# Graph message passing over two edge types with residual and row normalisation

A Trainium2 kernel in raw Bass, and a series of changes to it. Each change is traced through the code, then its result is given.

Edges of the first nodes are handled densely: DVE turns edge keys into one-hot operands, PE's `build` counts edges into PSUM, ACT's `evacuate` copies the counts to `cnt`, and `apply` multiplies them with a high and low split of `x`. Edges of the remaining nodes are handled in pairs of groups: Pool gathers source rows into 20 `rows` slots, PE's `gather_sums` reduces them, ACT's `take_sums` copies the sums, and DVE adds them into sliding windows. One list of steps drives PE, ACT and DVE, and the small transposes and unit outputs share the PSUM buffer `misc` as numbered jobs under `misc_full` and `misc_free`. Finished units go through the weights, a rectified residual and a row normalisation, and SP stores them. Semaphores with absolute counts order the engines, and a slow general path follows if the summed degrees do not equal the edge count.

## The inputs

The reference program's inputs, by name, type and shape:

~~~text
x: float32 [12500, 128]
src: int32 [400000]
dst: int32 [400000]
edge_type_2: int32 [400000]
L0_gnn_W_data: float32 [128, 128]
L0_gnn_b_data: float32 [128]
L0_gnn_W_control: float32 [128, 128]
L0_gnn_b_control: float32 [128]
L0_gnn_W_self: float32 [128, 128]
L0_gnn_b_self: float32 [128]
~~~

## The kernel

This version passes the check below. Parts that the changes do not touch are left out, as marked.

~~~python
from collections import namedtuple
from contextlib import ExitStack
import numpy as np
import concourse.bass as bass
from concourse import mybir
F32 = mybir.dt.float32
F32R = mybir.dt.float32r
BF16 = mybir.dt.bfloat16
F16 = mybir.dt.float16
I32 = mybir.dt.int32
ALU = mybir.AluOpType
ACT = mybir.ActivationFunctionType
AX = mybir.AxisListType
P = 128
D = 128
GT = 5
WIN = 32
EPS = 1e-5
WIDE = 512
BLOCK = 64
BLOCKS = 98
DENSE = BLOCK * BLOCKS
GATHER_0 = 1555
EPOCH = 8
EPOCH_NODES = 4 * 2 * GT * EPOCH
MARGIN = 64
SPAN = EPOCH_NODES + 2 * MARGIN + WIN
WIN_0 = 4 * GATHER_0 - MARGIN
KEY_TILES = 1605
EW = 64
SLOTS = 20
ROW = 2 * D
AHEAD = 2
BUILD_AT = 0
APPLY_AT = BUILD_AT + 4
PORTIONS = (6, 12, 12, 12, 7)
XB = 7
FIRST_X = 6
XS = 7
DKCH = 15
FIFTH = (0, 0, 1, 1, 2, 2, 3, 3, 4, 4)
Unit = namedtuple("Unit", "n0 r turn out dense buf c0")
def gnn_resnorm(nc, x, src, dst, etype, w_data, b_data, w_ctrl, b_ctrl, w_self, b_self, out):
    N, _ = x.shape
    E, = src.shape
    TILES = E // P
    GROUPS = (TILES - GATHER_0) // GT
    PAIRS = GROUPS // 2
    EPOCHS = -(-PAIRS // EPOCH)
    BATCHES = BLOCKS * 8
    KGROUPS = -(-BLOCKS // 4)
    XBLOCKS = -(-N // P)
    HALF = XBLOCKS // 2
    XCH = XBLOCKS // XB
    XLAST = N - (XBLOCKS - 1) * P
    KCOLS = KEY_TILES // DKCH
    LISTS = [min(P, GROUPS - b * P) for b in range(-(-GROUPS // P))]
    assert (TILES - GATHER_0) % (2 * GT) == 0 and BLOCKS % 2 == 0 and XBLOCKS % XB == 0 and DENSE > WIN_0
    assert KEY_TILES % DKCH == 0 and SLOTS == AHEAD * 2 * GT and sum(PORTIONS) == HALF
    gather_step = [(BATCHES + APPLY_AT) * r // PAIRS for r in range(PAIRS)]
    taken = set()
    def place(s):
        while s in taken:
            s += 1
        taken.add(s)
        return s
    sum_step = [place(s + 1) for s in gather_step]
    key_step = {g: place(32 * g - 6) for g in range(1, KGROUPS)}
    ptr_step = {g: place(8 if g == 1 else 32 * (g - 1)) for g in range(1, KGROUPS)}
    block_step = [place(APPLY_AT + 8 * k + 10) for k in range(BLOCKS)]
    assert all(b == a + 1 for a, b in zip(gather_step, sum_step))
    wanted = []
    for u in range(BLOCKS // 2):
        t = block_step[2 * u + 1] + 4
        wanted.append((t, Unit(P * u, P, t, t + 1, True, u % 2, 0)))
    for e in range(EPOCHS):
        base = WIN_0 + EPOCH_NODES * e
        n0 = max(base, DENSE)
        n1 = N if e == EPOCHS - 1 else base + EPOCH_NODES
        k = -(-(n1 - n0) // P)
        cut = [n0 + (n1 - n0) * i // k for i in range(k + 1)]
        end = sum_step[min(EPOCH * (e + 1), PAIRS) - 1]
        for i in range(k):
            t, o = ((9, 10), (11, 15), (19, 23))[i]
            wanted.append((end + t, Unit(cut[i], cut[i + 1] - cut[i], end + t, end + o, False, e % 2, cut[i] - base)))
    tail_wanted = [w for w in wanted if w[1].n0 == DENSE - P or w[0] >= sum_step[-1] + 5 and not w[1].dense]
    ends = [w[1] for w in tail_wanted]
    TAIL = len(ends)
    assert TAIL == 4 and ends[0].dense and not any(v.dense for v in ends[1:])
    units = []
    for s, v in sorted((w for w in wanted if w not in tail_wanted), key=lambda w: w[1].out):
        s = place(max(s, units[-1].turn + 1 if units else 0))
        units.append(v._replace(turn=s, out=place(max(s + 1, v.out, units[-1].out + 1 if units else 0))))
    assert all(b.turn > a.out for a, b in zip(units, units[2:]))
    UNITS = len(units)
    turn_at = {v.turn: i for i, v in enumerate(units)}
    out_at = {v.out: i for i, v in enumerate(units)}
    assert len(turn_at) == UNITS and len(out_at) == UNITS
    for v in units:
        if not v.dense:
            e = (v.n0 - WIN_0) // EPOCH_NODES
            assert e + 2 >= EPOCHS or v.out + 2 < sum_step[EPOCH * (e + 2) - 1]
        else:
            u = v.n0 // P
            assert v.out < block_step[min(2 * u + 4, BLOCKS - 1)]
    TURN_END = BATCHES + 3
    STEPS = max(taken) + 4
    gather_at = {s: r for r, s in enumerate(gather_step)}
    sums_at = {s: r for r, s in enumerate(sum_step)}.get
    keys_at = {s: g for g, s in key_step.items()}.get
    ptr_at = {s: g for g, s in ptr_step.items()}.get
    block_turn_at = {s: k for k, s in enumerate(block_step)}.get
    hot_at = {gather_step[r - 2] + 2: r for r in range(2, PAIRS)}
    epoch_at = {sum_step[EPOCH * (e + 1) - 1] + 1: e for e in range(EPOCHS - 1)}
    key_round = {min(r for r in range(PAIRS) if gather_step[r] >= s + (12 if g == 1 else 16)): g
                 for g, s in ptr_step.items()}
    def posted_at(s):
        k, r = divmod(s - APPLY_AT - 8, 8)
        return k if r == 0 and 0 <= k < BLOCKS else None
    def batch_at(s):
        n = s - BUILD_AT
        return n if 0 <= n < BATCHES else None
    def split_at(s):
        return [c for c in (FIRST_X + 2 * s, FIRST_X + 2 * s + 1) if c < XCH]
    def dkeys_at(s):
        return s - 3 if 3 < s < DKCH + 3 else None
    job, jobs = {}, 2
    for s in range(STEPS):
        here = [k for k, f in (("keys", keys_at), ("ptr", ptr_at), ("sums", sums_at),
                               ("block", block_turn_at), ("turn", turn_at.get), ("out", out_at.get))
                if f(s) is not None]
        assert len(here) <= 1, (s, here)
        if here:
            job[s] = jobs
            jobs += 1
    JOBS = jobs
    def key_job(g):
        return 1 if g == 0 else job[key_step[g]]
    def ptr_job(g):
        return 0 if g == 0 else job[ptr_step[g]]
    ctx = ExitStack()
    with ctx:
        def sb(name, shape, dt=F32):
            return ctx.enter_context(nc.sbuf_tensor(name, shape, dt))
        def under(name, shape):
            with nc.sbuf_tensor(name, shape, F32) as t:
                return t
        def sem(name):
            return ctx.enter_context(nc.semaphore(name))
        def psum(name, cols=WIDE):
            return ctx.enter_context(nc.psum_tensor(name, [P, cols], F32))
        key_dram = nc.dram_tensor("key_dram", [KEY_TILES * P * 3 // (3 * EW), 3 * EW], F32).ap()
        key0_dram = nc.dram_tensor("key0_dram", [KCOLS * P * 3 // (3 * EW), 3 * EW], F32).ap()
# ... lines 154 to 156 left out
        cnt = sb("cnt", [P, 2, HALF, P], F32R)
        acc = sb("acc", [P, 2, 2, SPAN])
        acc_deg = sb("acc_deg", [P, 2, SPAN])
        rows = sb("rows", [P, SLOTS, D + 1])
        hot = sb("hot", [P, 2, 2 * GT, 2 * WIN])
        hot_p = sb("hot_p", [P, 16, P, 2], BF16)
        hot_q = sb("hot_q", [P, 12, 2 * HALF, 2], BF16)
# ... lines 164 to 222 left out
        def region(b0, nb, dt):
            return x2_raw[:, b0:b0 + nb, :].rearrange("p b c -> p (b c)").bitcast(dt)
        L = GT * P
# ... lines 226 to 228 left out
        SLOTS_E = EPOCHS * 2 * EPOCH
        low_all = region(58, 6, I32)[0:1, GROUPS:GROUPS + SLOTS_E]
        low_i = low_all[:, 0:GROUPS]
        O = GROUPS + SLOTS_E
        base_f = region(58, 6, F32)[0:1, O:O + GROUPS]
        w_nat = region(58, 6, F32)[:, O + GROUPS:O + GROUPS + 3 * D].rearrange("p (k d) -> p k d", d=D)
        K = KCOLS
# ... lines 236 to 243 left out
        LW = 256
# ... lines 245 to 258 left out
        HOT = slice(0, 2 * WIN)
        TABLES = slice(2 * WIN, 2 * WIN + P + 2 * XBLOCKS)
# ... lines 261 to 344 left out
        LATE_UNITS = -(-N // P)
        WINDOWS = -(-N // LW)
        assert WINDOWS * LW == XBLOCKS * P
        def late_rows(u):
            return min(P, N - u * P)
        @block.sync
        def _(sp):
            def load_lists(b):
                for k, view in enumerate((src_g, dst_g, typ_g)):
                    sp.dma_start(list_i[b][k][0:LISTS[b], :], view[b * P:b * P + LISTS[b], :]
                                 ).then_inc(lists_loaded[b], 16)
            def load_window(g):
                w0 = max(0, BLOCK * g - 32)
                sp.dma_start(win_i[:, 0:P], dst_v[w0:w0 + P, :]).then_inc(win_loaded[g % 2], 16)
                sp.dma_start(win_i[:, P:P + 1], dst_v[w0 + 1:w0 + 1 + P, 0:1], allow_slow_non_contiguous=True
                             ).then_inc(win_loaded[g % 2], 16)
# ... lines 361 to 368 left out
            def load_unit(i, n0, r):
                sp.dma_start(x_u[0:r, i % 3, :], x[n0:n0 + r, :]).then_inc(xu_loaded[i % 3], 16)
            def store_unit(i, n0, r):
                sp.wait_ge(out_ready, i + 1)
                sp.dma_start(out[n0:n0 + r, :], y_sb[0:r, i % 2, :]).then_inc(out_written[i % 2], 16)
            def load_dkeys(c):
                for k, view in enumerate((src_k, dst_k, typ_k)):
                    sp.dma_start(dk_in[c % 2][k], view[c, :, :]).then_inc(dkeys_loaded[c % 2], 16)
            def store_dkeys(c):
                sp.wait_ge(dkeys_ready, c + 1)
                if c == 0:
                    sp.dma_start(key0_flat, dk_f).then_inc(dkeys_written, 16)
                sp.dma_start(key_flat[c, :, :], dk_f).then_inc(dkeys_written, 16)
# ... lines 382 to 413 left out
            for s in range(STEPS):
                g = ptr_at(s + 2)
                if g is not None and g + 1 < KGROUPS:
                    sp.wait_ge(win_taken, g + 1)
                    load_window(g + 1)
# ... lines 419 to 424 left out
                if s == TURN_END - 24:
                    sp.wait_ge(ptr_ready, KGROUPS)
                    sp.wait_ge(keys_ready, KGROUPS)
                    for j, v in enumerate(ends):
                        sp.dma_start(end_x[0:v.r, j, :], x[v.n0:v.n0 + v.r, :]).then_inc(end_loaded, 16)
            def store_end(j):
                v = ends[j]
                sp.dma_start(out[v.n0:v.n0 + v.r, :], end_out[0:v.r, j, :]).then_inc(end_written, 16)
# ... lines 433 to 438 left out
            sp.wait_ge(flag_ready, 1)
            general = sp.value_load(flag[0:1, 0:1], min_val=0, max_val=1)
            with sp.If(general > 0):
                for k, b in enumerate((b_data, b_ctrl)):
# ... lines 443 to 461 left out
        def _(pool):
            pool.memset(ident[:, :], 0.0).then_inc(ident_zero, 1)
            pool.iota(part_i[:, 0:1], pattern=[[0, 1]], base=0, channel_multiplier=1).then_inc(iota_done, 1)
            pool.wait_ge(ident_zero, 1)
            pool.affine_select(out=ident[:, :], in_=ident[:, :], compare_op=ALU.not_equal, fill=1.0, base=0,
                               pattern=[[-1, P]], channel_multiplier=1).then_inc(ident_ready, 1)
            pool.iota(hot_i, pattern=[[1, 2], [2, WIN]], base=0, channel_multiplier=0
                      ).then_inc(iota_done, 1)
            pool.iota(low_all, pattern=[[EPOCH_NODES, EPOCHS], [0, 2 * EPOCH]], base=WIN_0,
                      channel_multiplier=0).then_inc(iota_done, 1)
            pool.iota(iota_q, pattern=[[HALF, 2], [XBLOCKS, 2], [1, HALF]], base=1, channel_multiplier=0
                      ).then_inc(iota_done, 1)
            pool.iota(iota_p, pattern=[[1, P]], base=0, channel_multiplier=0).then_inc(iota_done, 1)
            pool.iota(iota_i, pattern=[[4, 2], [8, 32], [1, 4]], base=0, channel_multiplier=0
                      ).then_inc(iota_done, 1)
            def gather_keys(g):
                pool.wait_ge(ptr_ready, g + 1)
                if g < 2:
                    pool.wait_ge(dkeys_written, 16 * (DKCH + 1 if g else 2))
                for h in range(2):
                    pool.indirect_dma_start(
                        out=key_raw[:, h, :], out_offset=None, in_=key_dram if g else key0_dram,
                        in_offset=bass.IndirectOffsetOnAxis(ap=key_at[:, h:h + 1], axis=1),
                    ).then_inc(keys_gathered, 16)
            pool.wait_ge(rows_ready, 1)
            for ps in range(PAIRS):
                if ps == 0:
                    pool.wait_ge(lists_stored, 2)
                if ps * 2 % P == 0 and ps > 0:
                    pool.wait_ge(lists_stored, 2 * (ps * 2 // P + 1))
                if ps >= AHEAD:
                    pool.wait_ge(rows_used, ps - AHEAD + 1)
                for i in range(2 * GT):
                    if ps >= AHEAD and i and FIFTH[i] != FIFTH[i - 1]:
                        n = gather_step[ps - AHEAD] + FIFTH[i]
                        if n < BATCHES:
                            pool.wait_ge(built, 2 * (n + 1))
                    slot = (2 * GT * ps + i) % SLOTS
                    col = (2 * ps + i % 2) * GT + i // 2
                    pool.indirect_dma_start(
                        out=rows[:, slot, 0:D], out_offset=None, in_=x,
                        in_offset=bass.IndirectOffsetOnAxis(ap=src_t[:, col:col + 1], axis=0),
                    ).then_inc(gathered[slot], 16)
                    if ps == 0 and i == 5:
                        gather_keys(0)
                if ps in key_round:
                    gather_keys(key_round[ps])
            pool.wait_ge(flag_ready, 1)
            general = pool.value_load(flag[0:1, 0:1], min_val=0, max_val=1)
            with pool.If(general > 0):
                pool.iota(iota_late, pattern=[[1, LW]], base=0, channel_multiplier=0).then_inc(iota_done, 1)
                with pool.Fori(0, TILES) as t:
                    pool.wait_ge(late_loaded, (t + 1) * 48)
# ... lines 515 to 520 left out
        def _(pe):
# ... lines 522 to 545 left out
            for b in range(1, len(LISTS)):
                turn_lists(b)
            def gather_sums(ps):
                pe.wait_ge(hot_ready, ps + 1)
                if ps:
                    pe.wait_ge(sg_ready, ps)
                for i in range(2 * GT):
                    g, j = i % 2, i // 2
                    slot = (2 * GT * ps + i) % SLOTS
                    pe.wait_ge(gathered[slot], 16 * (ps // AHEAD + 1))
                    part, st = slice(64 * g, 64 * g + 64), g * GT + j
                    last = pe.matmul(sum_ps[part, 0:D + 1], hot[:, ps % 2, st, :], rows[:, slot, 0:D + 1],
                                     start=(j == 0), stop=(j == GT - 1))
                last.then_inc(rows_used, 1)
            def build(n):
                q4 = n % 4
                pe.wait_ge(onehot_ready, n + 1)
                for z in range(2):
                    if 2 * n + z >= 2:
                        pe.wait_ge(evacuated, 2 * n + z - 1)
                    if n == 0:
                        pe.wait_ge(lists_stored, 2 * len(LISTS))
                    for j in range(4 * z, 4 * z + 4):
                        pair, r = divmod(j, 2)
                        for h in range(2):
                            part = slice(64 * h, 64 * h + 64)
                            o = WIDE * h + 2 * HALF * (j % 4)
                            last = pe.matmul(build_ps[z][:, o:o + 2 * HALF], hot_p[part, 4 * q4 + pair, :, r],
                                             hot_q[part, 4 * (n % 3) + pair, :, r], start=True, stop=True)
                    last.then_inc(built, 1)
            def apply(y, c):
                k, half = divmod(y, 2)
                if c == 0:
                    pe.wait_ge(evacuated, 8 * (y + 1))
                    if half == 0 and k:
                        pe.wait_ge(posted, k)
                    if y == 0:
                        pe.wait_ge(wt_ready, 1)
                b0, b1 = sum(PORTIONS[:c]), sum(PORTIONS[:c + 1])
                if k == 0:
                    pe.wait_ge(x2_ready, -(-(half * HALF + b1) // XB))
                for i in range(b0, b1):
                    b = half * HALF + i
                    last = pe.matmul(apply_ps[:, 0:ROW + 2], cnt[:, half, i, :], x2[:, b, :],
                                     start=(b == 0), stop=(b == XBLOCKS - 1))
                if c == 4:
                    last.then_inc(applied, 1)
            def turn_sums(ps):
                pe.wait_ge(sg_ready, ps + 1)
                pe.matmul(misc[0:2, P:P + 64], zg[:, ps % 2, :], picks[:, 0, :], start=True, stop=True)
                pe.transpose(misc[:, 0:P], sg[:, ps % 2, 0:D], ident[:, :]).then_inc(misc_full, 1)
            def turn_block(k):
                pe.wait_ge(posted, k + 1)
                pe.matmul(misc[0:2, P:P + 64], zd[:, :], picks[:, 1, :], start=True, stop=True)
                pe.transpose(misc[:, 0:P], sd[:, :], ident[:, :]).then_inc(misc_full, 1)
            def turn_keys(g):
                pe.wait_ge(keys_ready, g + 1)
                pe.transpose(misc[:, 0:P], key_n[:, 0, :, :].rearrange("p h e -> p (h e)"), ident[:, :])
                pe.transpose(misc[:, P:2 * P], key_n[:, 1, :, :].rearrange("p h e -> p (h e)"), ident[:, :]
                             ).then_inc(misc_full, 1)
            def turn_x(i):
                v = units[i]
                pe.wait_ge(xu_loaded[i % 3], 16 * (i // 3 + 1))
                pe.transpose(misc[:, 0:v.r], x_u[0:v.r, i % 3, :], ident[0:v.r, 0:v.r]).then_inc(misc_full, 1)
# ... lines 610 to 616 left out
            def unit_out(i):
                v = units[i]
                pe.wait_ge(wt_ready, 1)
                if v.dense:
                    sums = [fin[:, v.buf, t, 0:v.r] for t in range(2)]
                    deg = fin_deg[:, v.buf, 0:v.r]
                else:
                    sums = [acc[:, v.buf, t, v.c0:v.c0 + v.r] for t in range(2)]
                    deg = acc_deg[:, v.buf, v.c0:v.c0 + v.r]
                o = misc[0:v.r, 0:D]
                pe.matmul(o, x_t[:, i % 2, 0:v.r], w_t[:, 0, :], start=True, stop=False)
                pe.matmul(o, sums[0], w_t[:, 1, :], start=False, stop=False)
                pe.matmul(o, sums[1], w_t[:, 2, :], start=False, stop=False)
                pe.matmul(o, deg, bias3[:, :], start=False, stop=True).then_inc(misc_full, 1)
            pe.wait_ge(misc_free, 1)
            turn_keys(0)
            for s in range(STEPS):
                y, c = divmod(s - APPLY_AT, 4)
                if c == 0 and 0 < y <= 2 * BLOCKS:
                    apply(y - 1, 4)
                if batch_at(s) is not None:
                    build(batch_at(s))
                if s in gather_at:
                    gather_sums(gather_at[s])
                if s in job:
                    pe.wait_ge(misc_free, job[s])
                if keys_at(s) is not None:
                    turn_keys(keys_at(s))
                if ptr_at(s) is not None:
                    starts_to_rows(ptr_at(s))
                if s == TURN_END:
                    turn_ends()
                if sums_at(s) is not None:
                    turn_sums(sums_at(s))
                if block_turn_at(s) is not None:
                    turn_block(block_turn_at(s))
                if s in turn_at:
                    turn_x(turn_at[s])
                if s in out_at:
                    unit_out(out_at[s])
                if 0 <= y < 2 * BLOCKS:
                    apply(y, c)
            for j, v in enumerate(ends):
                if j == 0:
                    pe.wait_ge(end_xt_ready, 1)
                    pe.wait_ge(misc_free, job[block_step[BLOCKS - 1]] + 1)
                    sums, deg = [fin[:, v.buf, t, :] for t in range(2)], fin_deg[:, v.buf, :]
                    assert v.r == P
                else:
                    pe.wait_ge(misc_free, JOBS)
                    sums = [acc[:, v.buf, t, v.c0:v.c0 + v.r] for t in range(2)]
                    deg = acc_deg[:, v.buf, v.c0:v.c0 + v.r]
                o = end_ps[j][0:v.r, :]
                pe.matmul(o, end_xt[:, j, 0:v.r], w_t[:, 0, :], start=True, stop=False)
                pe.matmul(o, sums[0], w_t[:, 1, :], start=False, stop=False)
                pe.matmul(o, sums[1], w_t[:, 2, :], start=False, stop=False)
# ... lines 673 to 676 left out
            pe.wait_ge(flag_ready, 1)
            general = pe.value_load(flag[0:1, 0:1], min_val=0, max_val=1)
            with pe.If(general > 0):
                with pe.Fori(0, TILES) as t:
# ... lines 681 to 703 left out
        def _(act):
# ... lines 705 to 712 left out
            def split_hi(c):
                full = XB if c < XCH - 1 else XB - 1
                act.wait_ge(xs_loaded[c % XS], 16 * (c // XS + 1 + (full < XB)))
                if c == XCH - 1:
                    act.wait_ge(tail_ready, 1)
                last = act.activation(x2[:, c * XB:c * XB + full, 0:D],
                                      xs[c % XS][:, 0:full * D].rearrange("p (b d) -> p b d", d=D), ACT.Copy)
                if full < XB:
                    last = act.activation(x2[0:XLAST, XBLOCKS - 1, 0:D], xs[c % XS][0:XLAST, full * D:XB * D],
                                          ACT.Copy)
                last.then_inc(hi_ready, 1)
            def take_sums(ps):
                act.wait_ge(rows_used, ps + 1)
                act.activation(sg[:, ps % 2, :], sum_ps[:, 0:D + 1], ACT.Copy).then_inc(act_step, 1)
                act.wait_ge(act_step, ps + 1)
                act.activation(zg[:, ps % 2, :], t_mask[:, 0, :], ACT.Copy,
                               scale=sg[:, ps % 2, D:D + 1]).then_inc(sg_ready, 1)
            def evacuate(n):
                y, q4 = divmod(n, 4)
                if q4 == 0 and y >= 2:
                    act.wait_ge(applied, y - 1)
                if n == 4:
                    act.wait_ge(x2_ready, XCH)
                for z in range(2):
                    act.wait_ge(built, 2 * n + z + 1)
                    c0 = 32 * q4 + 16 * z
                    o = cnt[:, y % 2, :, c0:c0 + 16].rearrange("p b (h m) -> p b h m", h=2)
                    i = build_ps[z][:, :].rearrange("p (h c) -> p h c", h=2)[:, :, 0:8 * HALF]
                    act.activation(o, i.rearrange("p h (m b) -> p b h m", b=HALF), ACT.Copy
                                   ).then_inc(evacuated, 1)
# ... lines 743 to 747 left out
            def take_keys(g):
                act.activation(key_pq[:, g % 2, :, :].rearrange("p k q -> p (k q)"), misc[:, 0:2 * P], ACT.Copy
                               ).then_inc(misc_free, 1)
            def take_x(i):
                act.activation(x_t[:, i % 2, 0:units[i].r], misc[:, 0:units[i].r], ACT.Copy
                               ).then_inc(misc_free, 1)
            def deviate(i, r):
                act.wait_ge(mv_ready, i + 1)
                act.activation(std[0:r, i % 2:i % 2 + 1], mv[0:r, i % 2, 1:2], ACT.Sqrt, bias=eps_t[0:r, 0:1]
                               ).then_inc(std_ready, 1)
# ... lines 758 to 761 left out
                               ).then_inc(out_ready, 1)
            store_lists(0)
            for c in range(FIRST_X):
                split_hi(c)
                if c == 1:
                    act.wait_ge(weights_turned, 1)
                    act.activation(w_t[:, :, :].rearrange("p k d -> p (k d)"), apply_ps[:, 0:3 * D],
                                   ACT.Copy).then_inc(wt_ready, 1)
                if c == 2 or c == 3:
                    store_lists(c - 1)
            act.wait_ge(misc_full, key_job(0) + 1)
            take_keys(0)
            for s in range(STEPS):
                for c in split_at(s):
                    split_hi(c)
                if batch_at(s) is not None:
                    evacuate(batch_at(s))
                if s in gather_at:
                    take_sums(gather_at[s])
                if block_turn_at(s) is not None or keys_at(s) is not None or s in turn_at:
                    act.wait_ge(misc_full, job[s] + 1)
                if block_turn_at(s) is not None:
                    take_block(block_turn_at(s))
                if keys_at(s) is not None:
                    take_keys(keys_at(s))
                if s in turn_at:
                    take_x(turn_at[s])
                if s - 1 in out_at:
                    deviate(out_at[s - 1], units[out_at[s - 1]].r)
                if s - 3 in out_at:
                    normalise(out_at[s - 3], units[out_at[s - 3]].r)
                if s == TURN_END + 1:
                    act.wait_ge(end_turned, 1)
                    for j, v in enumerate(ends):
                        last = act.activation(end_xt[:, j, 0:v.r], build_ps[0][:, j * P:j * P + v.r], ACT.Copy)
                    last.then_inc(end_xt_ready, 1)
            act.wait_ge(end_mv_ready, 1)
            act.activation(end_std[:, :], end_mv[:, :, 1], ACT.Sqrt, bias=eps_t[:, 0:1]).then_inc(end_std_ready, 1)
            act.wait_ge(end_scales_ready, 1)
            for j in range(1, TAIL, 2):
                r = ends[j].r
                act.activation(end_out[0:r, j, :], end_y[0:r, j, :], ACT.Identity, bias=end_shift[0:r, j:j + 1],
                               scale=end_rstd[0:r, j:j + 1]).then_inc(end_act_done, 1)
            act.wait_ge(flag_ready, 1)
            general = act.value_load(flag[0:1, 0:1], min_val=0, max_val=1)
            with act.If(general > 0):
                with act.Fori(0, TILES) as t:
# ... lines 809 to 819 left out
        def _(dve):
            steps = [0]
            def step(ins):
                ins.then_inc(dve_step, 1)
                steps[0] += 1
                dve.wait_ge(dve_step, steps[0])
# ... lines 826 to 846 left out
            dve.tensor_single_scalar(part_i[:, 7:8], part_i[:, 3:4], 1, ALU.bitwise_and)
            step(dve.tensor_single_scalar(low[:, 0:1], part_i[:, 1:2], float(EPOCH_NODES), ALU.mult))
            dve.tensor_scalar(low[:, 1:2], low[:, 0:1], float(WIN_0 + SPAN - WIN), None, ALU.add)
            step(dve.tensor_scalar(low[:, 0:1], low[:, 0:1], float(WIN_0), None, ALU.add))
            def prepare_lists(b):
                k = LISTS[b]
                back = -float(EPOCH_NODES * (P // (2 * EPOCH)) * b)
                s_i, d_i, t_i = list_i[b]
                s_f, k_f, r_f = list_f
                dve.wait_ge(lists_loaded[b], 48)
                if b:
                    dve.wait_ge(lists_turned, 2 * b)
                dve.tensor_copy(s_f[0:k, :], s_i[0:k, :])
                step(dve.tensor_single_scalar(base_p[0:k, b, 0:1], d_i[0:k, 0:1], back, ALU.add))
                step(dve.tensor_scalar(base_p[0:k, b, 1:2], base_p[0:k, b, 0:1], low[0:k, 0:1], low[0:k, 1:2],
                                       ALU.max, ALU.min))
                step(dve.tensor_scalar(r_f[0:k, :], d_i[0:k, :], back, base_p[0:k, b, 1:2], ALU.add, ALU.subtract))
                dve.scalar_tensor_tensor(out=k_f[0:k, :], in0=t_i[0:k, :], scalar=0.5,
                                         in1=r_f[0:k, :], op0=ALU.mult, op1=ALU.add).then_inc(lists_ready, 1)
# ... lines 866 to 875 left out
            def make_hot(ps):
# ... lines 877 to 883 left out
                dve.tensor_tensor(hot[:, ps % 2, :, :],
                                  const_ps[:, HOT].unsqueeze(1).to_broadcast([P, 2 * GT, 2 * WIN]),
                                  keys.unsqueeze(2).to_broadcast([P, 2 * GT, 2 * WIN]),
                                  ALU.is_equal).then_inc(hot_ready, 1)
            def prepare_dense_keys(c):
                s_i, d_i, t_i = dk_in[c % 2]
                kf = dk_f.rearrange("p (e k) -> p e k", k=3)
                dve.wait_ge(dkeys_loaded[c % 2], 48 * (c // 2 + 1))
                if c:
                    dve.wait_ge(dkeys_written, 16 * (c + 1))
                dve.tensor_copy(kf[:, :, 2], d_i)
                step(dve.tensor_single_scalar(dk_p, s_i, P - 1, ALU.bitwise_and))
                dve.tensor_copy(kf[:, :, 0], dk_p)
                step(dve.tensor_single_scalar(s_i, s_i, 7, ALU.logical_shift_right))
                dve.scalar_tensor_tensor(out=kf[:, :, 1], in0=t_i, scalar=float(XBLOCKS), in1=s_i,
                                         op0=ALU.mult, op1=ALU.add).then_inc(dkeys_ready, 1)
            prepare_dense_keys(0)
# ... lines 901 to 914 left out
            def find_starts(g):
                w0 = max(0, BLOCK * g - 32)
                if g:
                    dve.wait_ge(misc_full, ptr_job(g - 1) + 1)
                dve.wait_ge(win_loaded[g % 2], 32 * (g // 2 + 1))
                dve.tensor_single_scalar(win_f[:, 129:130], part_i[:, 0:1], float(P), ALU.mult)
                step(dve.tensor_single_scalar(win_f[:, 0:129], win_i[:, 0:129], -float(4 * BLOCK * g), ALU.add))
                dve.sem_inc(win_taken, 1)
                dve.tensor_single_scalar(win_f[:, 129:130], win_f[:, 129:130], float(P * w0), ALU.add)
                step(dve.tensor_scalar(start_hot[:, 0, :], iota_n[:, :], win_f[:, 0:1], None, ALU.is_gt))
                dve.scalar_tensor_tensor(out=start_hot[:, 1, :], in0=iota_n[:, :], scalar=win_f[:, 128:129],
                                         in1=start_hot[:, 0, :], op0=ALU.is_le, op1=ALU.mult
                                         ).then_inc(starts_ready, 1)
            def take_starts(g):
# ... lines 929 to 942 left out
                written = KEY_TILES * P if g else K * P
                dve.tensor_scalar(key_at[:, :], ptr[:, 3, :], float(written - EW), 3.0, ALU.min, ALU.mult
                                  ).then_inc(ptr_ready, 1)
            find_starts(0)
            def prepare_keys(g):
                dve.wait_ge(keys_gathered, 32 * (g + 1))
                if g:
                    dve.wait_ge(misc_free, key_job(g - 1) + 1)
                raw = key_raw[:, :, :].rearrange("p h (e k) -> p h e k", k=3)
                for h in range(2):
                    last = dve.tensor_scalar(key_ok[:, h, :], raw[:, h, :, 2], -float(4 * BLOCK * g),
                                             nodes[:, h:h + 1], ALU.add, ALU.is_equal)
                step(last)
                dve.tensor_copy(key_n[:, 0, :, :], raw[:, :, :, 0])
                dve.scalar_tensor_tensor(out=key_n[:, 1, :, :], in0=raw[:, :, :, 1], scalar=1.0,
                                         in1=key_ok[:, :, :], op0=ALU.add, op1=ALU.mult).then_inc(keys_ready, 1)
# ... lines 959 to 975 left out
            def split_lo(c):
                full = XB if c < XCH - 1 else XB - 1
                dve.wait_ge(hi_ready, c + 1)
                if (c + 1) * XB > 58:
                    dve.wait_ge(lists_turned, 2 * len(LISTS))
                    dve.wait_ge(weights_turned, 1)
                dve.memset(x2f[:, c * XB:(c + 1) * XB, ROW:ROW + 2], 1.0)
                last = dve.tensor_tensor(x2[:, c * XB:c * XB + full, D:ROW],
                                         xs[c % XS][:, 0:full * D].rearrange("p (b d) -> p b d", d=D),
                                         x2f[:, c * XB:c * XB + full, 0:D], ALU.subtract)
                if full < XB:
                    last = dve.tensor_tensor(x2[0:XLAST, XBLOCKS - 1, D:ROW],
                                             xs[c % XS][0:XLAST, full * D:XB * D],
                                             x2f[0:XLAST, XBLOCKS - 1, 0:D], ALU.subtract)
                last.then_inc(x2_ready, 1)
            def add_sums(ps):
                e = ps // EPOCH
                dve.wait_ge(misc_full, job[sum_step[ps]] + 1)
                for g in range(2):
                    base = dve.value_load(off_i[:, 2 * ps + g:2 * ps + g + 1], min_val=0, max_val=SPAN - WIN)
                    if ps or g:
                        dve.wait_ge(acc_step, 2 * ps + g)
                    dw = acc_deg[0:2, e % 2, bass.ds(base, WIN)]
                    dve.tensor_tensor(dw, misc[0:2, P + 32 * g:P + 32 * g + 32], dw, ALU.add)
                    aw = acc[:, e % 2, :, bass.ds(base, WIN)]
                    dve.tensor_tensor(aw, misc[:, 64 * g:64 * g + 64].rearrange("p (t w) -> p t w", t=2), aw,
                                      ALU.add).then_inc(acc_step, 1)
                dve.wait_ge(acc_step, 2 * ps + 2)
                dve.sem_inc(misc_free, 1)
            def next_epoch(e):
                a, b = e % 2, (e + 1) % 2
                tail = SPAN - EPOCH_NODES
                dve.tensor_copy(acc[:, b, :, 0:tail], acc[:, a, :, EPOCH_NODES:SPAN])
                dve.tensor_copy(acc_deg[0:2, b, 0:tail], acc_deg[0:2, a, EPOCH_NODES:SPAN])
                dve.memset(acc[:, b, :, tail:SPAN], 0.0)
                step(dve.memset(acc_deg[0:2, b, tail:SPAN], 0.0))
            def post(k):
                dve.wait_ge(applied, 2 * (k + 1))
# ... lines 1014 to 1018 left out
            def residual(i, r, from_ps, x_slot):
                dve.scalar_tensor_tensor(out=y_sb[0:r, i % 2, :], in0=from_ps[0:r, 0:D], scalar=0.0,
                                         in1=x_u[0:r, x_slot, :], op0=ALU.max, op1=ALU.add).then_inc(y_ready, 1)
                dve.wait_ge(y_ready, i + 1)
            def moments(i, r):
                step(dve.bn_stats(stats[0:r, i % 2, :], y_sb[0:r, i % 2, :]))
                dve.bn_aggr(mv[0:r, i % 2, :], stats[0:r, i % 2, :]).then_inc(mv_ready, 1)
            def scales(i, r):
                dve.wait_ge(std_ready, i + 1)
                step(dve.reciprocal(rstd[0:r, i % 2:i % 2 + 1], std[0:r, i % 2:i % 2 + 1]))
                dve.scalar_tensor_tensor(out=shift[0:r, i % 2:i % 2 + 1], in0=mv[0:r, i % 2, 0:1], scalar=-1.0,
                                         in1=rstd[0:r, i % 2:i % 2 + 1], op0=ALU.mult, op1=ALU.mult
                                         ).then_inc(scales_ready, 1)
            def take_out(i):
                v = units[i]
                dve.wait_ge(misc_full, job[v.out] + 1)
                if i >= 2:
                    dve.wait_ge(out_written[i % 2], 16 * (i // 2))
                residual(i, v.r, misc, i % 3)
                dve.sem_inc(misc_free, 1)
                deg = fin_deg[0:2, v.buf, 0:v.r] if v.dense else acc_deg[0:2, v.buf, v.c0:v.c0 + v.r]
                dve.tensor_reduce(deg_sum[:, i:i + 1], deg, AX.X, ALU.add)
                moments(i, v.r)
            split_lo(0)
            take_starts(0)
            make_hot(0)
            split_lo(1)
            dve.wait_ge(bases_loaded, 16)
            step(dve.tensor_tensor(base_f, base_i, low_i, ALU.subtract))
            step(dve.tensor_scalar(off_i, base_f, 0.0, float(SPAN - WIN), ALU.max, ALU.min))
            prepare_lists(1)
            split_lo(2)
            prepare_lists(2)
            split_lo(3)
            prepare_keys(0)
            split_lo(4)
            make_onehots(0)
            make_hot(1)
            split_lo(5)
            make_onehots(1)
            make_onehots(2)
            for s in range(STEPS):
                for c in split_at(s):
                    split_lo(c)
                if posted_at(s) is not None:
                    post(posted_at(s))
                if sums_at(s) is not None:
                    add_sums(sums_at(s))
                if ptr_at(s) is not None:
                    take_starts(ptr_at(s))
                if s in out_at:
                    take_out(out_at[s])
                if s in hot_at:
                    make_hot(hot_at[s])
                if batch_at(s + 3) is not None:
                    make_onehots(batch_at(s + 3))
                if s in epoch_at:
                    next_epoch(epoch_at[s])
                if s - 2 in out_at:
                    scales(out_at[s - 2], units[out_at[s - 2]].r)
                if ptr_at(s + 4) is not None:
                    find_starts(ptr_at(s + 4))
                if keys_at(s + 3) is not None:
                    prepare_keys(keys_at(s + 3))
                if dkeys_at(s) is not None:
                    prepare_dense_keys(dkeys_at(s))
            dve.wait_ge(misc_free, JOBS)
            for j, v in enumerate(ends):
                deg = fin_deg[0:2, v.buf, :] if v.dense else acc_deg[0:2, v.buf, v.c0:v.c0 + v.r]
                last = dve.tensor_reduce(deg_sum[:, UNITS + j:UNITS + j + 1], deg, AX.X, ALU.add)
            step(last)
            step(dve.tensor_reduce(deg_all[:, 0:1], deg_sum[:, :], AX.X, ALU.add))
            dve.sem_inc(total_ready, 1)
            for j in range(TAIL):
                dve.wait_ge(end_summed, j + 1)
                r = ends[j].r
                step(dve.scalar_tensor_tensor(out=end_y[0:r, j, :], in0=end_ps[j][0:r, :], scalar=0.0,
                                              in1=end_x[0:r, j, :], op0=ALU.max, op1=ALU.add))
                step(dve.bn_stats(end_stats[0:r, j, :], end_y[0:r, j, :]))
                last = dve.bn_aggr(end_mv[0:r, j, :], end_stats[0:r, j, :])
# ... lines 1099 to 1108 left out
            dve.wait_ge(total_summed, 1)
            dve.tensor_single_scalar(flag[:, :], misc[0:1, 0:1], float(E), ALU.not_equal).then_inc(flag_ready, 1)
            dve.wait_ge(flag_ready, 1)
            general = dve.value_load(flag[0:1, 0:1], min_val=0, max_val=1)
            with dve.If(general > 0):
                dve.memset(fin_deg[0:2, 0, :], 0.0)
# ... lines 1115 to 1119 left out
                COUNT = 5 + WINDOWS
                with dve.Fori(0, TILES) as t:
# ... lines 1122 to 1139 left out
                    with dve.Fori(0, WINDOWS) as w:
                        dve.tensor_scalar(late_hot, iota_w, late[:, 1:2], None, ALU.is_equal
                                          ).then_inc(late_hot_ready, 1)
                        dve.wait_ge(late_hot_ready, t * WINDOWS + w + 1)
                        dve.tensor_single_scalar(late[:, 1:2], late[:, 1:2], float(-LW), ALU.add
                                                 ).then_inc(late_step, 1)
                        dve.wait_ge(late_summed, t * WINDOWS + w + 1)
# ... lines 1147 to 1158 left out
_INS = ["x", "src", "dst", "edge_type_2", "L0_gnn_W_data", "L0_gnn_b_data", "L0_gnn_W_control",
        "L0_gnn_b_control", "L0_gnn_W_self", "L0_gnn_b_self"]
def kernel(**inputs):
# ... lines 1162 to 1165 left out
    for name in _INS:
        a = np.ascontiguousarray(inputs[name])
        arrays[f"in_{name}"] = a
        args.append(nc.dram_tensor(f"in_{name}", a.shape, mybir.dt.from_np(a.dtype), kind="ExternalInput").ap())
    out = nc.dram_tensor("out", arrays["in_x"].shape, F32, kind="ExternalOutput").ap()
# ... lines 1171 to 1174 left out
~~~

## The check

Each version is built for the chip and then run in the instruction-level simulator with its race detector on. The run must end, and the outputs must be finite and agree with the reference within bounds. A version can fail by a data race (a PSUM bank conflict among them), a semaphore race, a deadlock, NaN or inf, wrong values, a read of memory that it has not written, or a refusal by the build. The simulator fills memory that was never written with NaN and refuses most reads of bytes that still belong to an earlier tile.

## Change 1, to the kernel above

~~~diff
--- before.py
+++ after.py
@@ -65,7 +65,7 @@
         taken.add(s)
         return s
     sum_step = [place(s + 1) for s in gather_step]
-    key_step = {g: place(32 * g - 6) for g in range(1, KGROUPS)}
+    key_step = {g: place(32 * g - 8) for g in range(1, KGROUPS)}
     ptr_step = {g: place(8 if g == 1 else 32 * (g - 1)) for g in range(1, KGROUPS)}
     block_step = [place(APPLY_AT + 8 * k + 10) for k in range(BLOCKS)]
     assert all(b == a + 1 for a, b in zip(gather_step, sum_step))
@@ -634,10 +634,10 @@
                 y, c = divmod(s - APPLY_AT, 4)
                 if c == 0 and 0 < y <= 2 * BLOCKS:
                     apply(y - 1, 4)
+                if s in gather_at:
+                    gather_sums(gather_at[s])
                 if batch_at(s) is not None:
                     build(batch_at(s))
-                if s in gather_at:
-                    gather_sums(gather_at[s])
                 if s in job:
                     pe.wait_ge(misc_free, job[s])
                 if keys_at(s) is not None:
~~~

Each `key_step` entry for groups after the first is placed from `32 * g - 8` instead of `32 * g - 6`, and the PE loop calls `gather_sums` before `build` within a step. Two things are to be checked: whether the `gathered` counts that `gather_sums` awaits never depend on a `built` count from a later `build`, and whether `keys_gathered` and `keys_ready` can reach their counts by the earlier `turn_keys` step.

Pool awaits `built` only for `ps >= AHEAD`, with `n = gather_step[ps - AHEAD] + FIFTH[i]` and `FIFTH` ending at 4. ACT stores three lists of at most 128 groups, so there are at most 192 pairs, and entries of `gather_step` lie at least 788 // 192 = 4 apart. Batch n is built at PE step n, and `gather_sums(ps)` runs at least 8 steps after `gather_step[ps - 2]`. Each awaited batch is at least 4 steps old there, so running ahead of the same step's `build` closes no circle.

For g of 2 and more, `gather_keys(g)` follows the first pair r with `gather_step[r] >= ptr_step[g] + 16`, which is 32g - 16 or one more. Pair r's rows need batches up to 32g - 16, whose one-hots DVE makes in step 32g - 19. `prepare_keys(g)` stands in DVE step 32g - 11 or later. For g = 1 it stands in step 21 or later, behind `prepare_dense_keys(14)` in step 17 and the one-hots of batch 20. Both counts are reachable before `turn_keys(g)`.

Verdict: it passes the check.

Result: the version passed the check.

## Change 2, on top of change 1

~~~diff
--- before.py
+++ after.py
@@ -38,7 +38,7 @@
 FIRST_X = 6
 XS = 7
 DKCH = 15
-FIFTH = (0, 0, 1, 1, 2, 2, 3, 3, 4, 4)
+QUARTER = (0, 0, 0, 1, 1, 2, 2, 2, 3, 3)
 Unit = namedtuple("Unit", "n0 r turn out dense buf c0")
 def gnn_resnorm(nc, x, src, dst, etype, w_data, b_data, w_ctrl, b_ctrl, w_self, b_self, out):
     N, _ = x.shape
@@ -492,8 +492,8 @@
                 if ps >= AHEAD:
                     pool.wait_ge(rows_used, ps - AHEAD + 1)
                 for i in range(2 * GT):
-                    if ps >= AHEAD and i and FIFTH[i] != FIFTH[i - 1]:
-                        n = gather_step[ps - AHEAD] + FIFTH[i]
+                    if ps >= AHEAD and i and QUARTER[i] != QUARTER[i - 1]:
+                        n = gather_step[ps - AHEAD] + QUARTER[i]
                         if n < BATCHES:
                             pool.wait_ge(built, 2 * (n + 1))
                     slot = (2 * GT * ps + i) % SLOTS
@@ -774,10 +774,10 @@
             for s in range(STEPS):
                 for c in split_at(s):
                     split_hi(c)
+                if s in gather_at:
+                    take_sums(gather_at[s])
                 if batch_at(s) is not None:
                     evacuate(batch_at(s))
-                if s in gather_at:
-                    take_sums(gather_at[s])
                 if block_turn_at(s) is not None or keys_at(s) is not None or s in turn_at:
                     act.wait_ge(misc_full, job[s] + 1)
                 if block_turn_at(s) is not None:
~~~

Pool paces its row gathers by `QUARTER`, four batches per pair instead of five, and ACT calls `take_sums` before `evacuate` within a step. Two things are to be checked: whether `take_sums` waits only on a `rows_used` count that PE can raise before needing that step's `evacuated`, and whether each Pool wait on `built` names a batch that PE builds before the `gather_sums` needing those rows.

`take_sums(ps)` waits for `rows_used` at ps + 1, raised by the last matmul of `gather_sums(ps)`. In PE's step s that call stands before `build(s)`. Ahead of it PE has awaited `evacuated` only up to 2(s - 1), in `build(s - 1)` or in an `apply` of step s - 1, and `sg_ready` at ps, from an earlier pair. ACT's `evacuate(s - 1)` needs `build(s - 1)`, for some batches an `applied` count that PE raises no later than the top of step s - 1, and for batch 4 the `x2_ready` count that DVE completes in its step 3. PE can therefore raise `rows_used` while ACT has yet to reach `evacuate(s)`.

Pool's waits change at i = 3, 5 and 8 and name batches `gather_step[ps - 2]` plus 1, 2 and 3. Three stored lists bound the pairs at 192, so steps of consecutive pairs are at least 4 apart, and `gather_sums(ps)` runs 8 or more steps after `gather_step[ps - 2]`. All three batches are built by then. Slot reuse does not rest on this pacing: pair ps takes the slots of pair ps - 2 behind `rows_used` at ps - 1, and the Trainium skill ("TensorE: Matmul & The Clock Gate") states that matmuls complete in program order.

Verdict: it passes the check.

Result: the version passed the check.

## Change 3, on top of change 1

~~~diff
--- before.py
+++ after.py
@@ -634,10 +634,10 @@
                 y, c = divmod(s - APPLY_AT, 4)
                 if c == 0 and 0 < y <= 2 * BLOCKS:
                     apply(y - 1, 4)
+                if batch_at(s) is not None:
+                    build(batch_at(s))
                 if s in gather_at:
                     gather_sums(gather_at[s])
-                if batch_at(s) is not None:
-                    build(batch_at(s))
                 if s in job:
                     pe.wait_ge(misc_free, job[s])
                 if keys_at(s) is not None:
@@ -654,6 +654,10 @@
                     turn_x(turn_at[s])
                 if s in out_at:
                     unit_out(out_at[s])
+                if batch_at(s) is not None:
+                    build(batch_at(s))
+                if s in gather_at:
+                    gather_sums(gather_at[s])
                 if 0 <= y < 2 * BLOCKS:
                     apply(y, c)
             for j, v in enumerate(ends):
@@ -786,6 +790,10 @@
                     take_keys(keys_at(s))
                 if s in turn_at:
                     take_x(turn_at[s])
+                if batch_at(s) is not None:
+                    evacuate(batch_at(s))
+                if s in gather_at:
+                    take_sums(gather_at[s])
                 if s - 1 in out_at:
                     deviate(out_at[s - 1], units[out_at[s - 1]].r)
                 if s - 3 in out_at:
~~~

PE calls `build` before `gather_sums` again and calls both once more before `apply`, while ACT gains a further `evacuate` and `take_sums` after `take_x`. Two things are to be checked: whether `built` and `evacuated` advance by exactly the two per batch that their waits assume, and whether `rows_used` and `sg_ready` advance by exactly one per pair, as Pool, `gather_sums` and `turn_sums` assume.

PE's step now holds two `build(batch_at(s))` calls and ACT's step two `evacuate(batch_at(s))` calls, so `built` and `evacuated` each grow by four per batch. The guard in `build` is `if 2 * n + z >= 2`, followed by a wait for `evacuated` at 2n + z - 1. For n = 0 and z = 0 the guard is false.

In step 0 the first `build(0)` raises `built` to 1, and ACT's `evacuate(0)` begins to read `build_ps[0]`. PE goes on through `gather_sums(0)`, has no `misc` job in that step, and enters the second `build(0)`. That call waits for `onehot_ready` at 1 and `lists_stored` only, then writes `build_ps[0]` again. Nothing orders this write after ACT's read. The Trainium skill ("PSUM — Partial Sum Buffer") states that a TensorE write and a ScalarE read of one bank and quadrant at once raise an error.

`rows_used` also reaches 2 for pair 0, so Pool could refill pair 1's slots unread. The second `gather_sums(0)` stands behind the second `build(0)`, so the bank conflict is met first.

Verdict: it fails with a data race.

Result: the version failed with a data race.

~~~text
PsumBankConflict: PSUM bank conflict (core 0): PE WRITE(build0) and the earlier Activation READ(build0) both use PSUM bank 1, partitions 0-31, and nothing orders them: the earlier instruction is Activation instruction #23 and engine PE is only synchronized with Activation instructions through #20. Two engines may not access one 2048-byte PSUM bank within the same 32-partition quadrant at the same time, reads included and whether or not their bytes overlap (here partitions 0-127 on Activation and 0-127 on PE): the bank is one single-ported RAM per partition and the hardware does not arbitrate. On trn2 the NEFF runs to completion and NRT reports TRAINIUM_NC_ERROR_TYPE_PSUM_COLLISION (NRT_EXEC_COMPLETED_WITH_ERR, code 1004), a colliding read can return corrupted data and a colliding Activation or DVE write is mostly dropped; measured for every pairing of a PE write, an Activation read or write and a DVE read or write in one block, clean across quadrants and across banks. Order the two with a semaphore wait, or put them on different banks. (neuron-cc's scheduler fences such pairs, in a pass concourse does not run; Tile serializes the accesses to each PSUM bank.)
[cut]
~~~

## Change 4, on top of change 2

~~~diff
--- before.py
+++ after.py
@@ -1078,8 +1078,8 @@
                     scales(out_at[s - 2], units[out_at[s - 2]].r)
                 if ptr_at(s + 4) is not None:
                     find_starts(ptr_at(s + 4))
-                if keys_at(s + 3) is not None:
-                    prepare_keys(keys_at(s + 3))
+                if keys_at(s + 1) is not None:
+                    prepare_keys(keys_at(s + 1))
                 if dkeys_at(s) is not None:
                     prepare_dense_keys(dkeys_at(s))
             dve.wait_ge(misc_free, JOBS)
~~~

DVE calls `prepare_keys` one step ahead of a group's key step instead of three. Two things are to be checked: whether `keys_ready` reaches `g + 1` without DVE first waiting on a `misc_full` count that PE raises only after `turn_keys(g)`, and whether `key_pq` holds group `g` before the first `make_onehots` that reads it, with no wait cycle between DVE, PE and ACT.

`job` numbers rise with the step. In DVE steps up to `key_step[g] - 1`, `add_sums`, `take_out` and `find_starts` wait for `misc_full` at the job's number plus one, which is at most `job[key_step[g]]`. `turn_keys(g)` raises the count one higher. DVE therefore reaches `prepare_keys(g)` with only jobs that PE finishes before that turn.

A group covers four blocks of eight batches, so batch 32g reads group g first, and DVE makes it in step 32g - 3. `place` moves a key step past a sum step at most once, since sums are at least 4 apart, so `take_keys(g)` runs in ACT step 32g - 8 or 32g - 7. `evacuate(32g - 6)` follows it on a queue that the Trainium skill ("TensorE: Matmul & The Clock Gate") calls strict FIFO. `build(32g - 5)` waits for that evacuation. PE then raises `applied` to 8g - 2 in step 32g - 4, and DVE's `post(4g - 2)` waits for it in step 32g - 4. This chain needs no DVE step later than 32g - 6, where DVE may still have to free a `misc` job, so `key_pq` is filled and no circle forms.

Verdict: it passes the check.

Result: the version passed the check.

## Change 5, on top of change 1

~~~diff
--- before.py
+++ after.py
@@ -634,10 +634,6 @@
                 y, c = divmod(s - APPLY_AT, 4)
                 if c == 0 and 0 < y <= 2 * BLOCKS:
                     apply(y - 1, 4)
-                if s in gather_at:
-                    gather_sums(gather_at[s])
-                if batch_at(s) is not None:
-                    build(batch_at(s))
                 if s in job:
                     pe.wait_ge(misc_free, job[s])
                 if keys_at(s) is not None:
@@ -654,6 +650,10 @@
                     turn_x(turn_at[s])
                 if s in out_at:
                     unit_out(out_at[s])
+                if batch_at(s) is not None:
+                    build(batch_at(s))
+                if s in gather_at:
+                    gather_sums(gather_at[s])
                 if 0 <= y < 2 * BLOCKS:
                     apply(y, c)
             for j, v in enumerate(ends):
@@ -786,6 +786,10 @@
                     take_keys(keys_at(s))
                 if s in turn_at:
                     take_x(turn_at[s])
+                if batch_at(s) is not None:
+                    evacuate(batch_at(s))
+                if s in gather_at:
+                    take_sums(gather_at[s])
                 if s - 1 in out_at:
                     deviate(out_at[s - 1], units[out_at[s - 1]].r)
                 if s - 3 in out_at:
@@ -1078,8 +1082,8 @@
                     scales(out_at[s - 2], units[out_at[s - 2]].r)
                 if ptr_at(s + 4) is not None:
                     find_starts(ptr_at(s + 4))
-                if keys_at(s + 3) is not None:
-                    prepare_keys(keys_at(s + 3))
+                if keys_at(s + 1) is not None:
+                    prepare_keys(keys_at(s + 1))
                 if dkeys_at(s) is not None:
                     prepare_dense_keys(dkeys_at(s))
             dve.wait_ge(misc_free, JOBS)
~~~

PE calls `build` then `gather_sums` after a step's `misc` jobs, ACT gains `evacuate` and `take_sums` calls after `take_x`, and DVE calls `prepare_keys` one step ahead. Two things are to be checked: whether `evacuated` and `sg_ready` advance by exactly the per-batch and per-pair amounts that PE's waits assume, and whether PE reaches `build` without its `misc_free` wait depending on that step's `evacuate`.

PE calls `build` and `gather_sums` once per step, but ACT keeps its upper `evacuate` and `take_sums` and gains a second pair behind `take_x`. `evacuated` grows by four per batch where `build` assumes two, and `sg_ready` by two per pair where `gather_sums` and `turn_sums` assume one.

In ACT's step 0 the first `take_sums(0)` writes `sg[:, 0, :]`, waits for `act_step` at 1, and starts the `zg` copy that reads `sg` as its scale. The surplus `evacuate(0)` finds `built` already at 2. The surplus `take_sums(0)` then writes `sg[:, 0, :]` behind `rows_used` at 1, which was true before the `zg` copy began. The `act_step` wait covers only the first `sg` write, and ACT awaits no `sg_ready` in between, so nothing orders this write after that read.

PE's `misc_free` wait names jobs of earlier steps, whose ACT work needs no batch of this step, so that place holds. Two further faults belong to PE steps 1 and 2, while the `sg` race lies in step 0: `build(1)` awaits `evacuated` at 1 and can write `build_ps[0]` while the surplus `evacuate(0)` reads it, and `build(2)` can overwrite batch 1 unread, since the surplus calls already supply `evacuated` at 3.

Verdict: it fails with a data race.

Result: the version failed with a data race.

~~~text
RaceCondition: Single-core race (core 0)
WRITE(sg) without proper synchronization with prior op READ(sg) which is Activation instruction #26, but this WRITE is only synchronized with Activation instructions through #25.
Prior Instruction I-38069 : ACT Activation wait:S[act_step]>=1 out=[dt.float16@zg_set:[[4, 128], [1, 2]]] in=[dt.float32@t_mask_set:[[4, 128], [1, 2]], 0, dt.float32@sg_set+128:[[258, 128], [1, 1]], 0] func=ActivationFunctionType.Copy  update:S[sg_ready]++1
Current Instruction I-38075 : ACT Activation wait:S[rows_used]>=1 out=[dt.float32@sg_set:[[258, 128], [1, 129]]] in=[dt.float32@sum_ps_set:[[512, 128], [1, 129]], 0, 1, 0] func=ActivationFunctionType.Copy  update:S[act_step]++1
~~~
